# Front phase: two-deep buffers for the per-block ranking state, and a new place for the settling step in the vector engine's chunk loop

A Trainium2 kernel in raw Bass, reviewed for correctness before it was run.

## The reference

~~~python
import numpy as np
import jax
import jax.numpy as jnp
def _softmax(x, axis=-1):
    return jax.nn.softmax(x, axis=axis)
def _gelu(x):
    return jax.nn.gelu(x, approximate=True)
def _silu(x):
    return jax.nn.silu(x)
def _sigmoid(x):
    return jax.nn.sigmoid(x)
def _layernorm(x, axis=-1, eps=1e-05):
    m = jnp.mean(x, axis=axis, keepdims=True)
    v = jnp.var(x, axis=axis, keepdims=True)
    return (x - m) / jnp.sqrt(v + eps)
def _scatter_add(tgt, idx, src, axis=0):
    return tgt.at[idx].add(src)
def _segment_sum(src, seg, n):
    return jax.ops.segment_sum(src, seg, n)
kernel_name = 'mk_gnn_resnorm_d2_gnn_r8_f4b518'
def setup_inputs(seed: int=0):
    np.random.seed(seed)
    _w = jnp.asarray
    def _rec_inputs():
        import jax
        import jax.numpy as jnp
        _gk = jax.random.key(seed)
        x = -1.686e-05 + 1 * jax.random.normal(jax.random.fold_in(_gk, 1), (6250, 160), jnp.float32)
        src = jax.random.randint(jax.random.fold_in(_gk, 2), (100000,), 0, 6250, jnp.int32)
        dst = jax.random.randint(jax.random.fold_in(_gk, 3), (100000,), 0, 6250, jnp.int32)
        _o = jnp.argsort(dst, stable=True)
        src = src[_o]
        dst = dst[_o]
        edge_attr_10 = jax.random.uniform(jax.random.fold_in(_gk, 12), (100000, 10), jnp.float32, 0.0, 1)
        edge_attr_32 = 0.000196303 + 1.00016 * jax.random.normal(jax.random.fold_in(_gk, 13), (100000, 32), jnp.float32)
        edge_attr_4 = -0.000107899 + 1.00008 * jax.random.normal(jax.random.fold_in(_gk, 14), (100000, 4), jnp.float32)
        node_vec1 = -0.00915711 + 0.999674 * jax.random.normal(jax.random.fold_in(_gk, 16), (6250, 1), jnp.float32)
        return (x, src, dst, edge_attr_10, edge_attr_32, edge_attr_4, node_vec1)
    x, src, dst, edge_attr_10, edge_attr_32, edge_attr_4, node_vec1 = _rec_inputs()
    def _L0_gnn_setup():
        import jax, jax.numpy as jnp
        import numpy as np
        MUL0_N, MUL1_N = (64, 32)
        MUL0_E, MUL1_E = (8, 8)
        MUL0_H, MUL1_H = (64, 32)
        N_NODES, N_EDGES = (6250, 100000)
        D_NODE = MUL0_N + 3 * MUL1_N
        D_EDGE = MUL0_E + 3 * MUL1_E
        D_HID = MUL0_H + 3 * MUL1_H
        def _split(x, mul0, mul1):
            s = x[..., :mul0]
            v = x[..., mul0:].reshape(x.shape[0], mul1, 3)
            return (s, v)
        def fctp_messages(x, e, W1, W2, W3, W4):
            xs, xv = _split(x, MUL0_N, MUL1_N)
            es, ev = _split(e, MUL0_E, MUL1_E)
            inv_sqrt2 = 1.0 / np.sqrt(2.0)
            s1 = jnp.einsum('ea,eb,abc->ec', xs, es, W1) * (1.0 / np.sqrt(MUL0_N * MUL0_E))
            s2 = jnp.einsum('eai,ebi,abc->ec', xv, ev, W2) * (1.0 / (np.sqrt(3.0) * np.sqrt(MUL1_N * MUL1_E)))
            out_s = (s1 + s2) * inv_sqrt2
            v1 = jnp.einsum('ea,ebi,abc->eci', xs, ev, W3) * (1.0 / np.sqrt(MUL0_N * MUL1_E))
            v2 = jnp.einsum('eai,eb,abc->eci', xv, es, W4) * (1.0 / np.sqrt(MUL1_N * MUL0_E))
            out_v = (v1 + v2) * inv_sqrt2
            return jnp.concatenate([out_s, out_v.reshape(out_v.shape[0], -1)], axis=-1)
        key = jax.random.key(seed)
        ks = jax.random.split(key, 12)
        node_features = jax.random.normal(ks[0], (N_NODES, D_NODE), dtype=jnp.float32)
        edge_index = jax.random.randint(ks[1], (2, N_EDGES), 0, N_NODES, dtype=jnp.int64)
        edge_attr_tensor = jax.random.normal(ks[2], (N_EDGES, D_EDGE), dtype=jnp.float32)
        node_attr_scalar_raw = jax.random.normal(ks[3], (N_NODES, 1), dtype=jnp.float32)
        W1 = jax.random.normal(ks[4], (MUL0_N, MUL0_E, MUL0_H), dtype=jnp.float32)
        W2 = jax.random.normal(ks[5], (MUL1_N, MUL1_E, MUL0_H), dtype=jnp.float32)
        W3 = jax.random.normal(ks[6], (MUL0_N, MUL1_E, MUL1_H), dtype=jnp.float32)
        W4 = jax.random.normal(ks[7], (MUL1_N, MUL0_E, MUL1_H), dtype=jnp.float32)
        Wm = jax.random.normal(ks[8], (D_HID, D_HID), dtype=jnp.float32) / np.sqrt(D_HID)
        bm = jnp.zeros((D_HID,), dtype=jnp.float32)
        Wu = jax.random.normal(ks[9], (D_NODE + D_HID, D_NODE), dtype=jnp.float32) / np.sqrt(D_NODE + D_HID)
        bu = jnp.zeros((D_NODE,), dtype=jnp.float32)
        return {'node_features': node_features, 'edge_index': edge_index, 'edge_attr_tensor': edge_attr_tensor, 'node_attr_scalar_raw': node_attr_scalar_raw, 'W1': W1, 'W2': W2, 'W3': W3, 'W4': W4, 'Wm': Wm, 'bm': bm, 'Wu': Wu, 'bu': bu}
    _L0_gnn_all = _L0_gnn_setup()
    _L0_gnn_in = {k: v for k, v in _L0_gnn_all.items() if k in ('W1', 'W2', 'W3', 'W4', 'Wm', 'bm', 'Wu', 'bu')}
    del _L0_gnn_all
    def _L1_gnn_setup():
        import jax, jax.numpy as jnp
        import numpy as np
        N_NODES = 6250
        N_EDGES = 100000
        MUL0, MUL1 = (64, 32)
        N_BASIS, N_RADIAL = (10, 100)
        W_NUMEL = 192
        NUM_NEIGHBORS = 16.0
        INV_SQRT3 = np.float32(1.0 / np.sqrt(3.0))
        RELU_GAIN = np.float32(np.sqrt(2.0))
        FAN_L2 = np.float32(np.sqrt(MUL0 + MUL1))
        def _fctp_scalar_attr(x0, x1, a, W0, W1):
            o0 = x0 @ W0 * a * (1.0 / np.sqrt(W0.shape[0]))
            o1 = jnp.einsum('nud,uw->nwd', x1, W1) * a[..., None] * (1.0 / np.sqrt(W1.shape[0]))
            return (o0, o1)
        key = jax.random.key(seed)
        ks = jax.random.split(key, 16)
        return {'node_input': jax.random.normal(ks[0], (N_NODES, MUL0 + 3 * MUL1), jnp.float32), 'node_attr': jnp.ones((N_NODES, 1), jnp.float32), 'edge_attr': jax.random.normal(ks[1], (N_EDGES, 4), jnp.float32), 'edge_length_embedded': jax.random.uniform(ks[2], (N_EDGES, N_BASIS), dtype=jnp.float32), 'W_si0': jax.random.normal(ks[3], (MUL0, MUL0), jnp.float32), 'W_si1': jax.random.normal(ks[4], (MUL1, MUL1), jnp.float32), 'W_l1_0': jax.random.normal(ks[5], (MUL0, MUL0), jnp.float32), 'W_l1_1': jax.random.normal(ks[6], (MUL1, MUL1), jnp.float32), 'W_l2_00': jax.random.normal(ks[7], (MUL0, MUL0), jnp.float32), 'W_l2_10': jax.random.normal(ks[8], (MUL1, MUL0), jnp.float32), 'W_l2_01': jax.random.normal(ks[9], (MUL0, MUL1), jnp.float32), 'W_l2_11': jax.random.normal(ks[10], (MUL1, MUL1), jnp.float32), 'W_fc1': jax.random.normal(ks[11], (N_BASIS, N_RADIAL), jnp.float32), 'W_fc2': jax.random.normal(ks[12], (N_RADIAL, W_NUMEL), jnp.float32), 'edge_src': jax.random.randint(ks[13], (N_EDGES,), 0, N_NODES), 'edge_dst': jax.random.randint(ks[14], (N_EDGES,), 0, N_NODES)}
    _L1_gnn_all = _L1_gnn_setup()
    _L1_gnn_in = {k: v for k, v in _L1_gnn_all.items() if k in ('W_si0', 'W_si1', 'W_l1_0', 'W_l1_1', 'W_l2_00', 'W_l2_10', 'W_l2_01', 'W_l2_11', 'W_fc1', 'W_fc2')}
    del _L1_gnn_all
    return {'x': x, 'src': src, 'dst': dst, 'edge_attr_10': edge_attr_10, 'edge_attr_32': edge_attr_32, 'edge_attr_4': edge_attr_4, 'node_vec1': node_vec1, 'L0_gnn_W1': _L0_gnn_in['W1'], 'L0_gnn_W2': _L0_gnn_in['W2'], 'L0_gnn_W3': _L0_gnn_in['W3'], 'L0_gnn_W4': _L0_gnn_in['W4'], 'L0_gnn_Wm': _L0_gnn_in['Wm'], 'L0_gnn_bm': _L0_gnn_in['bm'], 'L0_gnn_Wu': _L0_gnn_in['Wu'], 'L0_gnn_bu': _L0_gnn_in['bu'], 'L1_gnn_W_si0': _L1_gnn_in['W_si0'], 'L1_gnn_W_si1': _L1_gnn_in['W_si1'], 'L1_gnn_W_l1_0': _L1_gnn_in['W_l1_0'], 'L1_gnn_W_l1_1': _L1_gnn_in['W_l1_1'], 'L1_gnn_W_l2_00': _L1_gnn_in['W_l2_00'], 'L1_gnn_W_l2_10': _L1_gnn_in['W_l2_10'], 'L1_gnn_W_l2_01': _L1_gnn_in['W_l2_01'], 'L1_gnn_W_l2_11': _L1_gnn_in['W_l2_11'], 'L1_gnn_W_fc1': _L1_gnn_in['W_fc1'], 'L1_gnn_W_fc2': _L1_gnn_in['W_fc2']}
def reference(x, src, dst, edge_attr_10, edge_attr_32, edge_attr_4, node_vec1, L0_gnn_W1, L0_gnn_W2, L0_gnn_W3, L0_gnn_W4, L0_gnn_Wm, L0_gnn_bm, L0_gnn_Wu, L0_gnn_bu, L1_gnn_W_si0, L1_gnn_W_si1, L1_gnn_W_l1_0, L1_gnn_W_l1_1, L1_gnn_W_l2_00, L1_gnn_W_l2_10, L1_gnn_W_l2_01, L1_gnn_W_l2_11, L1_gnn_W_fc1, L1_gnn_W_fc2):
    import jax
    import jax.numpy as jnp
    def _L0_gnn_ref(node_features, edge_index, edge_attr_tensor, node_attr_scalar_raw, W1, W2, W3, W4, Wm, bm, Wu, bu):
        import jax, jax.numpy as jnp
        import numpy as np
        MUL0_N, MUL1_N = (64, 32)
        MUL0_E, MUL1_E = (8, 8)
        MUL0_H, MUL1_H = (64, 32)
        N_NODES, N_EDGES = (6250, 100000)
        D_NODE = MUL0_N + 3 * MUL1_N
        D_EDGE = MUL0_E + 3 * MUL1_E
        D_HID = MUL0_H + 3 * MUL1_H
        def _split(x, mul0, mul1):
            s = x[..., :mul0]
            v = x[..., mul0:].reshape(x.shape[0], mul1, 3)
            return (s, v)
        def fctp_messages(x, e, W1, W2, W3, W4):
            xs, xv = _split(x, MUL0_N, MUL1_N)
            es, ev = _split(e, MUL0_E, MUL1_E)
            inv_sqrt2 = 1.0 / np.sqrt(2.0)
            s1 = jnp.einsum('ea,eb,abc->ec', xs, es, W1) * (1.0 / np.sqrt(MUL0_N * MUL0_E))
            s2 = jnp.einsum('eai,ebi,abc->ec', xv, ev, W2) * (1.0 / (np.sqrt(3.0) * np.sqrt(MUL1_N * MUL1_E)))
            out_s = (s1 + s2) * inv_sqrt2
            v1 = jnp.einsum('ea,ebi,abc->eci', xs, ev, W3) * (1.0 / np.sqrt(MUL0_N * MUL1_E))
            v2 = jnp.einsum('eai,eb,abc->eci', xv, es, W4) * (1.0 / np.sqrt(MUL1_N * MUL0_E))
            out_v = (v1 + v2) * inv_sqrt2
            return jnp.concatenate([out_s, out_v.reshape(out_v.shape[0], -1)], axis=-1)
        row, col = (edge_index[0], edge_index[1])
        tp = fctp_messages(node_features[col], edge_attr_tensor, W1, W2, W3, W4)
        messages = tp @ Wm + bm
        agg = jax.ops.segment_sum(messages, row, num_segments=N_NODES)
        upd = jnp.concatenate([node_features, agg], axis=-1) @ Wu + bu
        return node_features + upd
    def _L1_gnn_ref(node_input, node_attr, edge_src, edge_dst, edge_attr, edge_length_embedded, W_si0, W_si1, W_l1_0, W_l1_1, W_l2_00, W_l2_10, W_l2_01, W_l2_11, W_fc1, W_fc2):
        import jax, jax.numpy as jnp
        import numpy as np
        N_NODES = 6250
        N_EDGES = 100000
        MUL0, MUL1 = (64, 32)
        N_BASIS, N_RADIAL = (10, 100)
        W_NUMEL = 192
        NUM_NEIGHBORS = 16.0
        INV_SQRT3 = np.float32(1.0 / np.sqrt(3.0))
        RELU_GAIN = np.float32(np.sqrt(2.0))
        FAN_L2 = np.float32(np.sqrt(MUL0 + MUL1))
        def _fctp_scalar_attr(x0, x1, a, W0, W1):
            o0 = x0 @ W0 * a * (1.0 / np.sqrt(W0.shape[0]))
            o1 = jnp.einsum('nud,uw->nwd', x1, W1) * a[..., None] * (1.0 / np.sqrt(W1.shape[0]))
            return (o0, o1)
        N = node_input.shape[0]
        x0 = node_input[:, :MUL0]
        x1 = node_input[:, MUL0:].reshape(N, MUL1, 3)
        a = node_attr
        h = jax.nn.relu(edge_length_embedded @ W_fc1 * (1.0 / np.sqrt(N_BASIS))) * RELU_GAIN
        w = h @ W_fc2 * (1.0 / np.sqrt(N_RADIAL))
        w0, w1, w2, w3 = (w[:, :64], w[:, 64:128], w[:, 128:160], w[:, 160:192])
        si0, si1 = _fctp_scalar_attr(x0, x1, a, W_si0, W_si1)
        l0, l1 = _fctp_scalar_attr(x0, x1, a, W_l1_0, W_l1_1)
        y0 = l0[edge_src]
        y1 = l1[edge_src]
        e0 = edge_attr[:, :1]
        e1 = edge_attr[:, 1:4]
        m0 = w0 * y0 * e0
        m1 = (w1 * y0)[:, :, None] * e1[:, None, :]
        m2 = (w2 * e0)[:, :, None] * y1
        m3 = w3 * jnp.einsum('eud,ed->eu', y1, e1) * INV_SQRT3
        inv = np.float32(1.0 / np.sqrt(NUM_NEIGHBORS))
        s0 = jax.ops.segment_sum(m0, edge_dst, num_segments=N) * inv
        s1 = jax.ops.segment_sum(m1, edge_dst, num_segments=N) * inv
        s2 = jax.ops.segment_sum(m2, edge_dst, num_segments=N) * inv
        s3 = jax.ops.segment_sum(m3, edge_dst, num_segments=N) * inv
        o0 = (s0 @ W_l2_00 + s3 @ W_l2_10) * a / FAN_L2
        o1 = (jnp.einsum('nud,uw->nwd', s1, W_l2_01) + jnp.einsum('nud,uw->nwd', s2, W_l2_11)) * a[..., None] / FAN_L2
        out0 = si0 + 0.5 * o0
        out1 = si1 + 0.5 * o1
        return jnp.concatenate([out0, out1.reshape(N, 3 * MUL1)], axis=1)
    edge_index = jnp.stack([src, dst])
    x = _layernorm(x + _L0_gnn_ref(x, edge_index, edge_attr_32, node_vec1, L0_gnn_W1, L0_gnn_W2, L0_gnn_W3, L0_gnn_W4, L0_gnn_Wm, L0_gnn_bm, L0_gnn_Wu, L0_gnn_bu), axis=-1)
    x = _layernorm(x + _L1_gnn_ref(x, node_vec1, src, dst, edge_attr_4, edge_attr_10, L1_gnn_W_si0, L1_gnn_W_si1, L1_gnn_W_l1_0, L1_gnn_W_l1_1, L1_gnn_W_l2_00, L1_gnn_W_l2_10, L1_gnn_W_l2_01, L1_gnn_W_l2_11, L1_gnn_W_fc1, L1_gnn_W_fc2), axis=-1)
    return x
_drawn_inputs = setup_inputs
def setup_inputs(seed=0):
    import zlib
    import numpy as np
    out = dict(_drawn_inputs(seed))
    spreads = {'L0_gnn_bm': (0.0, 0.1), 'L0_gnn_bu': (0.0, 0.28)}
    factors = {}
    for name, (base, spread) in spreads.items():
        noise = np.random.default_rng([zlib.crc32(name.encode()), seed]).standard_normal(out[name].shape)
        drawn = base * np.exp(spread * noise) if base else spread * noise
        out[name] = jnp.asarray(drawn.astype(out[name].dtype))
    for name, factor in factors.items():
        out[name] = (out[name] * factor).astype(out[name].dtype)
    return out
~~~

## The kernel before

This version passed the check below.

Parts that the change does not touch are left out, as marked.

~~~python
import math
from contextlib import ExitStack
import concourse.bass as bass
from concourse import mybir
F32 = mybir.dt.float32
I32 = mybir.dt.int32
BF16 = mybir.dt.bfloat16
U8 = mybir.dt.uint8
ALU = mybir.AluOpType
ACT = mybir.ActivationFunctionType
AX = mybir.AxisListType
P = 128
NODES, EDGES = 6250, 100000
BLOCKS = 50
NODE_ROWS = BLOCKS * P
TILES = 784
PAD_NODE = NODES
CHUNK = 16
CHUNKS = TILES // CHUNK
BATCH = 4
BATCHES = TILES // BATCH
ENTRY = 6
FIELD = 8
PAIRS = TILES // 2
WINDOW = 4
SPAN = 40
FAST_BLOCKS = -(-NODES // P)
TPB = 4
BLOCK_EDGES = TPB * P
EDGE_BLOCKS = TILES // TPB
MEAN_NODES = 32
DRIFT = 50
SUB = 42
GROUP = 3 * SUB
GROUPS = -(-NODES // GROUP)
PART = 12
PARTS = NODES // GROUP // PART
TAIL = CHUNK * P
LAP = 3
LAP_NODES = LAP * GROUP
LAP_COLUMNS = 546
LAP_TAIL = LAP_COLUMNS - LAP_NODES
SUM_PARTS = 6
EDGE_PAIRS = -(-EDGES // (2 * P))
MSG = 320
TABLE_ROWS = NODE_ROWS + P
DUMP = NODE_ROWS
S, V, D = 64, 32, 160
ROWS = 18
SLOTS = ROWS * P
LEAST = 14 * P
NB = 32
GW = NB * D
MW = D + 1
RW = D + 2
UW = 384
COPIES = 4
EPS = 1e-5
# ... lines 59 to 114 left out
def build_program(nc, t, out):
    ctx = ExitStack()
    with ctx:
        def sb(name, shape, dt=F32, where=ctx):
            return where.enter_context(nc.sbuf_tensor(name, shape, dt))
        def ps(name, shape, where=ctx):
            return where.enter_context(nc.psum_tensor(name, shape, F32))
        def sem(name, where=ctx):
            return where.enter_context(nc.semaphore(name))
        def dram(name, shape):
            return nc.dram_tensor(name, shape, F32).ap()
# ... lines 126 to 133 left out
        v.length_parts = nc.dram_tensor("length_parts", (30, TILES * P + TAIL), BF16).ap()
        v.ring_places = nc.dram_tensor("ring_places", (1, BATCHES * ENTRY), I32).ap()
        v.near_rows = nc.dram_tensor("near_rows", (1, TILES * P), U8).ap()
# ... lines 137 to 153 left out
        v.bucket = sb("bucket", [P, BLOCKS * CHUNK])
        v.before = sb("before", [P, P])
        v.earlier = sb("earlier", [P, CHUNK, CHUNK])
        v.held = [sb(f"held{k}", [P, FAST_BLOCKS]) for k in range(2)]
# ... lines 158 to 176 left out
        v.spread_ready, v.root_ready, v.part_ready, v.fast_stores = [sem(f"f_{name}") for name in ("spread_ready", "root_ready", "part_ready", "fast_stores")]
        layer1_edges(nc, t, v, out)
        layer1_nodes(nc, t, v, out)
def front_phase(nc, t, v):
    with ExitStack() as local:
        sb = lambda name, shape, dt=F32: v.sb(name, shape, dt, local)
        sem = lambda name: v.sem(name, local)
        TAIL_ROWS = SLOTS - LEAST
        LEAD = 3
        RANK_LEAD = 2
        CLEARED_AT_ONCE = 2
        CLEAR_PIECES = -(-FAST_BLOCKS // CLEARED_AT_ONCE)
        TAILS_CLEAR = CLEAR_PIECES + 4
        TILE_RING = 16
        SLOT_SETS = 4
        SET = 8
        SPREADS = 3
        IDS_RING = 3
        UNIT = NB // 2
        UNITS = 2 * FAST_BLOCKS
        RING = 5
        RING_QUADS = RING * UNIT
        WRAP = WINDOW - 1
        PARTS6 = 6
        ring = sb("quad_ring", [P, RING_QUADS + WRAP, D])
        work = sb("front_work", [P, 64 * P])
        features = [work[:, 4 * P * h:4 * P * h + 4 * P].rearrange("p (a b) -> p a b", b=P) for h in range(4)]
        spread = [work[:, 16 * P * (1 + g):16 * P * (2 + g)].rearrange("p (j e) -> p j e", j=WINDOW) for g in range(SPREADS)]
        opening = work[:, 16 * P:64 * P]
        grid = opening[0:CHUNKS, 0:16 * P].bitcast(I32).rearrange("c (j e) -> c j e", j=CHUNK)
        falls = opening[0:CHUNKS, 16 * P:32 * P]
        near = opening[0:CHUNKS, 32 * P:36 * P].bitcast(U8).rearrange("c (j e) -> c j e", j=CHUNK)
        tile_first = v.src_col[:].bitcast(I32)
        bucket_int = work[:, 0:TILES].bitcast(I32)
        local_int = work[:, 8 * P:8 * P + TILES].bitcast(I32)
        ids = [sb(f"near_ids{n}", [P, CHUNK * P], U8) for n in range(IDS_RING)]
        message = sb("message", [P, TILE_RING, RW])
        slots_now = [sb(f"slots_now{g}", [P, SET], I32) for g in range(SLOT_SETS)]
        wa, wb = sb("w_first", [P, 512]), sb("w_second", [P, 256])
        alone = [[sb(f"x_alone{k}{m}", [P, P]) for m in range(4)] for k in range(2)]
        g = [sb(f"g{k}", [P, NB, D]) for k in range(2)]
        hot, count = sb("r_hot", [P, FAST_BLOCKS, CHUNK]), sb("r_count", [P, FAST_BLOCKS])
        ties, tied = sb("r_ties", [P, CHUNK, CHUNK]), sb("r_tied", [P, CHUNK])
        picked, ahead, place = sb("r_picked", [P, CHUNK, FAST_BLOCKS]), sb("r_ahead", [P, CHUNK]), sb("r_place", [P, CHUNK])
        full, spare_row = sb("r_full", [P, CHUNK]), sb("spare_row", [P, CHUNK])
        zeros = sb("zeros", [P, TAIL_ROWS * RW // P])
        fc1_all = sb("fc1_all", [96, 100])
        fc1_part = [sb(f"fc1_part{n}", [96, 100], BF16) for n in range(3)]
        next_first = sb("next_first", [CHUNKS, 1], I32)
        fall = sb("fall", [CHUNKS, 4])
        misfit = sb("misfit", [FAST_BLOCKS, 6])
        held_early = sb("held_early", [P, FAST_BLOCKS])
        course = sb("course", [P, EDGE_BLOCKS])
        origin = sb("origin", [1, EDGE_BLOCKS])
        steps = sb("steps", [P, EDGE_BLOCKS])
        beyond = sb("beyond", [P, 2, EDGE_BLOCKS])
        excess = sb("excess", [P, 2])
        entry = sb("entry", [CHUNKS, CHUNK // BATCH, ENTRY], I32)
        long = sb("long", [CHUNKS, CHUNK])
        fourth = sb("fourth", [CHUNKS, 4, CHUNK // 2])
        small = sb("small", [CHUNKS, 8, CHUNK])
        least, most, base, over, quad = (small[:, n, :] for n in range(5))
        lowest, highest = sb("lowest", [CHUNKS, CHUNK]), sb("highest", [CHUNKS, CHUNK])
        turns = sb("turns", [CHUNKS, 1, 20])
        laps = sb("laps", [CHUNKS, CHUNK, 20])
        ints = sb("ints", [CHUNKS, 3, CHUNK], I32)
        chunk = sb("chunk", [CHUNKS, 1])
        quarter = sb("quarter", [P, 1], I32)
        quarter_f = sb("quarter_f", [P, 1])
        bank = [v.ps(f"g_bank{k}", [P, 512], local) for k in range(8)]
        p_pair, p_unit, p_rank = bank[0:4], bank[4:7], bank[7]
        weights_in, sources_in, filled, apart = sem("weights_in"), sem("sources_in"), sem("filled"), sem("apart")
        weights_scaled = sem("weights_scaled")
        FILLED = 9
        G_CLEARED = FILLED + 2
        LATE_CLEARED = G_CLEARED + 5
        x_in = [sem(f"x_in{k}") for k in range(2)]
        g_out = [sem(f"g_out{k}") for k in range(2)]
        units_full, units_taken = sem("units_full"), sem("units_taken")
        v.counted = counted = sem("r_counted")
        ranks_full, held_ready, rank_chain, tie_chain = sem("ranks_full"), sem("held_ready"), sem("r_rank_chain"), sem("r_tie_chain")
        loaded, scaled, fc1_split, merged, cleared = sem("loaded"), sem("scaled"), sem("fc1_split"), sem("merged"), sem("cleared")
        grid_in, firsts_in, iotas, chain_sem = sem("grid_in"), sem("firsts_in"), sem("iotas"), sem("w_chain")
        tables_ready, tables_out, near_ready = sem("tables_ready"), sem("tables_out"), sem("near_ready")
# ... lines 261 to 271 left out
        with nc.Block() as block:
# ... lines 273 to 278 left out
            def _(pool):
# ... lines 280 to 288 left out
                pool.iota(v.dump_before[:], [[0, P]], base=DUMP, channel_multiplier=1,
                          allow_small_or_imprecise_dtypes=True).then_inc(filled, 1)
                pool.memset(v.before[:], 1.0).then_inc(filled, 1)
                pool.memset(v.earlier[:], 1.0).then_inc(filled, 1)
                pool.wait_ge(filled, 5)
                pool.affine_select(out=v.ident[:], in_=v.ident[:], compare_op=ALU.not_equal, fill=1.0,
                                   base=0, pattern=[[-1, P]], channel_multiplier=1).then_inc(filled, 1)
                pool.affine_select(out=v.dump_before[:], in_=v.dump_before[:], compare_op=ALU.is_gt, fill=0.0,
                                   base=0, pattern=[[-1, P]], channel_multiplier=1).then_inc(filled, 1)
                pool.affine_select(out=v.before[:], in_=v.before[:], compare_op=ALU.is_gt, fill=0.0,
                                   base=0, pattern=[[1, P]], channel_multiplier=-1).then_inc(filled, 1)
                pool.affine_select(out=v.earlier[:], in_=v.earlier[:], compare_op=ALU.is_gt, fill=0.0,
# ... lines 301 to 330 left out
        STARTS_AT = 6
        assert len(late_loads) <= CHUNKS - 8
        with nc.Block(no_gpsimd_drain=True) as block:
# ... lines 334 to 421 left out
                pool.wait_ge(tables_out, 32)
                pool.dma_start(v.places[:], v.ring_places).then_inc(tables_out, 16)
                for n, cleared_now in enumerate((zeros[:], fc1_all[:], v.w_post[:], v.w_nodes[:], v.w_tail[32:64, :])):
                    pool.wait_ge(filled, G_CLEARED + n)
                    pool.memset(cleared_now, 0.0).then_inc(filled, 1)
                unrolled(pool, TILES, CHUNK, (0, scatter))
            @block.tensor
            def _(pe):
                words = {}
                OF_RING = "a place is a quad between 0 and UNITS * UNIT less the ring's laps before it, a column 0 or D"
                def load_words(batch):
                    if batch >= BATCHES:
                        return
                    words[batch] = nc.values_load_multi_w_load_instructions(
                        v.places[:, ENTRY * batch:ENTRY * batch + BATCH], [mybir.EngineType.PE], min_val=0, max_val=2 ** 17 - 1,
                        skip_runtime_bounds_check_because="a word is a place and, FIELD bits up, a place or a column")[1]
                def unit(b, j):
                    if b >= FAST_BLOCKS:
                        return
                    n = b * PARTS6 + j
                    xs, into = alone[b % 2], p_unit[n % len(p_unit)]
                    if n == 0:
                        pe.wait_ge(weights_scaled, 4)
                    if j == 0:
                        pe.wait_ge(x_in[b % 2], b // 2 * 64 + 64)
                    if n >= len(p_unit):
                        pe.wait_ge(units_taken, n - len(p_unit) + 1)
                    if j < 4:
                        last = pe.matmul(into[:], xs[j][:], wa[:], start=True, stop=True)
                    else:
                        m = 2 * (j - 4)
                        pe.matmul(into[:, 0:256], xs[m][:], wb[:], start=True, stop=True)
                        last = pe.matmul(into[:, 256:512], xs[m + 1][:], wb[:], start=True, stop=True)
                    last.then_inc(units_full, 1)
                def rank(b):
                    if b >= FAST_BLOCKS:
                        return
                    pe.wait_ge(counted, b + 1)
                    if b:
                        pe.wait_ge(held_ready, b)
                        pe.wait_ge(rank_chain, b * 7)
                    pe.matmul(p_rank[:, 0:FAST_BLOCKS], v.before[:], count[:], start=True, stop=False)
                    pe.matmul(p_rank[:, 0:FAST_BLOCKS], v.ones[:], v.held[b % 2][:], start=False, stop=True).then_inc(ranks_full, 1)
                def expand(i, k):
                    pair = i * (CHUNK // 2) + k
                    batch, bank_now = pair // 2, p_pair[pair % len(p_pair)]
                    if pair == 0:
                        pe.wait_ge(tables_out, 48)
                        load_words(0)
                        for u in range(2):
                            pe.wait_ge(quads_in[u], 16)
                    if pair == 4:
                        pe.wait_ge(quads_in[2], 16)
                    if k % 4 == 0 and pair:
                        u = i * 2 + k // 4 + 2
                        if u == RING - 1:
                            pe.wait_ge(quads_in[0], 32)
                        if u < UNITS:
                            pe.wait_ge(quads_in[u % RING], (u // RING + 1) * (32 if u % RING == 0 else 16))
                    if pair % 2 == 1:
                        load_words(batch + 1)
                    pe.wait_ge(built, batch + 1)
                    if pair >= len(p_pair):
                        pe.wait_ge(copied, pair - len(p_pair) + 1)
                    for n in range(2):
                        q = pair % 2 * 2 + n
                        slot = nc.s_assert_within(words[batch][q] & (2 ** FIELD - 1), 0, RING_QUADS - 1, skip_runtime_bounds_check_because=OF_RING)
                        for j in range(WINDOW - 1):
                            pe.matmul(bank_now[:, n * D:n * D + D], spread[batch % SPREADS][:, j, q * P:q * P + P],
                                      ring[:, bass.ds(slot + j, 1), :].rearrange("p a b -> p (a b)"), start=(n == 0 and j == 0), stop=False)
                    m = pair % 2
                    slot = nc.s_assert_within(words[batch][2 * m] >> FIELD, 0, RING_QUADS + WRAP - 1, skip_runtime_bounds_check_because=OF_RING)
                    column = nc.s_assert_within(words[batch][2 * m + 1] >> FIELD, 0, D, skip_runtime_bounds_check_because=OF_RING)
                    pe.matmul(bank_now[:, bass.ds(column, D)], spread[batch % SPREADS][:, WINDOW - 1, m * P:m * P + P],
                              ring[:, bass.ds(slot, 1), :].rearrange("p a b -> p (a b)"), start=False, stop=True).then_inc(expanded, 1)
                def produce(i, k):
                    if k < PARTS6:
                        unit(i + LEAD, k)
                    elif k == PARTS6:
                        rank(i + RANK_LEAD)
                for b in range(LEAD):
                    for j in range(PARTS6):
                        unit(b, j)
# ... lines 505 to 514 left out
                for m, (m0, m1) in enumerate(((0, P), (P, MW))):
                    pe.matmul(bank[1 + m][0:m1 - m0, 0:D], v.wm_t[:, 0, m0:m1], v.wu_bot[:, 0, :], start=True, stop=False)
                    last = pe.matmul(bank[1 + m][0:m1 - m0, 0:D], v.wm_t[0:32, 1, m0:m1], v.wu_bot[0:32, 1, :], start=False, stop=True)
                last.then_inc(merged, 1)
                pe.wait_ge(excess_ready, 1)
                pe.wait_ge(misfit_ready, 1)
                pe.matmul(violations[0:1, 0:1], chunk[:, 0:1], v.ones[0:CHUNKS, 0:1], start=True, stop=False)
                pe.matmul(violations[0:1, 0:1], misfit[:, 3:4], v.ones[0:FAST_BLOCKS, 0:1], start=False, stop=True).then_inc(violations_summed, 1)
                for k in range(2):
                    pe.matmul(bank[5][0:1, 8:9], excess[:, k:k + 1], v.ones[:, 0:1], start=(k == 0), stop=False)
                pe.matmul(bank[5][0:1, 8:9], fall[:, 2:3], v.ones[0:CHUNKS, 0:1], start=False, stop=True).then_inc(violations_summed, 1)
            @block.scalar
            def _(act):
# ... lines 528 to 603 left out
            def _(dve):
# ... lines 605 to 669 left out
                    tables.link(dve.tensor_tensor(fourth[:, 2, :], of_pair[:, :, 0], of_pair[:, :, 1], ALU.mult))
                    tables.link(dve.tensor_reduce(fourth[:, 3, 0:1], fourth[:, 2, :], AX.X, ALU.add))
                    tables.link(dve.tensor_reduce(chunk[:, 0:1], small[:, 7, :], AX.X, ALU.add))
                    tables.link(dve.tensor_tensor(chunk[:, 0:1], chunk[:, 0:1], fourth[:, 3, 0:1], ALU.add))
                def block_bases():
                    dve.wait_ge(firsts_in, 16)
                    tables.step(dve.tensor_copy(v.block_base[:, 1:], tile_first.rearrange("p (b j) -> p b j", j=TPB)[:, 1:, 0]))
                    tables.link(dve.memset(v.block_base[:, 0:1], 0.0))
                    tables.step(dve.tensor_tensor(v.sum_column[:], v.block_base[0:1, :], origin[:], ALU.subtract))
                    tables.step(dve.tensor_tensor(steps[:, 0:EDGE_BLOCKS - 1], v.block_base[:, 1:], v.block_base[:, 0:EDGE_BLOCKS - 1], ALU.subtract))
                    tables.step(dve.tensor_scalar(steps[:, EDGE_BLOCKS - 1:], v.block_base[:, EDGE_BLOCKS - 1:], -1.0, float(NODES - 1), ALU.mult, ALU.add))
                    tables.link(dve.tensor_tensor(course[:], course[:], v.block_base[:], ALU.subtract))
                    tables.step(dve.tensor_scalar(beyond[:, 0, :], steps[:], float(SUB - 1), None, ALU.is_gt, ALU.add, accum_out=excess[:, 0:1]))
                    tables.link(dve.tensor_tensor(course[:], course[:], course[:], ALU.mult))
                    dve.tensor_scalar(beyond[:, 1, :], course[:], float(DRIFT * DRIFT), None, ALU.is_gt, ALU.add, accum_out=excess[:, 1:2]).then_inc(excess_ready, 1)
                def weights():
                    dve.wait_ge(loaded, 16 * len(late_loads))
                    dve.tensor_copy(v.src_col[:], v.src_int[:])
                    dve.tensor_copy(v.dst_col[:], v.dst_int[:])
                    for weight, k in ((v.w_nodes[0:S, 0:128], 1.0 / math.sqrt(S)), (v.w_nodes[S:P, 128:320], 1.0 / math.sqrt(V)),
                                      (v.w_out0, 0.125 / math.sqrt(96.0)), (v.w_out1, 0.125 / math.sqrt(96.0)),
                                      (v.fc1, math.sqrt(2.0 / 10.0)), (v.fc2, 0.1),
                                      (fc1_all, math.sqrt(2.0 / 10.0)), (v.w_post, 0.125 / math.sqrt(96.0))):
                        whole = weight[:, :]
                        dve.tensor_scalar(whole, whole, k, None, ALU.mult).then_inc(scaled, 1)
                    dve.wait_ge(scaled, 8)
                    dve.tensor_scalar(v.fc2[:, 160:192], v.fc2[:, 160:192], 1.0 / math.sqrt(3.0), None, ALU.mult)
                def weight_parts():
                    dve.tensor_copy(fc1_part[0][:], fc1_all[:]).then_inc(fc1_split, 1)
                    for n in range(1, 3):
                        dve.wait_ge(fc1_split, 2 * n - 1)
                        dve.tensor_tensor(fc1_all[:], fc1_all[:], fc1_part[n - 1][:], ALU.subtract).then_inc(fc1_split, 1)
                        dve.wait_ge(fc1_split, 2 * n)
                        dve.tensor_copy(fc1_part[n][:], fc1_all[:]).then_inc(fc1_split, 1)
                    dve.wait_ge(fc1_split, 5)
                    for n in range(3):
                        dve.tensor_copy(v.fc1_parts[32 * n:32 * n + 32, :], fc1_part[n][32 * n:32 * n + 32, :])
                def tally(b):
                    if b >= FAST_BLOCKS:
                        return
                    own = v.bucket[:, b * CHUNK:b * CHUNK + CHUNK]
                    if b:
                        dve.wait_ge(rank_chain, b * 5)
                    chain = Chain(dve, tie_chain, b * 7)
                    chain.step(dve.tensor_tensor(hot[:], own.unsqueeze(1).broadcast_to([P, FAST_BLOCKS, CHUNK]),
                                                 v.count_row[:, 0:FAST_BLOCKS].unsqueeze(2).broadcast_to([P, FAST_BLOCKS, CHUNK]), ALU.is_equal))
                    chain.link(dve.tensor_tensor(ties[:], own.unsqueeze(2).broadcast_to([P, CHUNK, CHUNK]),
                                                 own.unsqueeze(1).broadcast_to([P, CHUNK, CHUNK]), ALU.is_equal))
                    dve.tensor_reduce(count[:], hot[:], AX.X, ALU.add).then_inc(counted, 1)
                    chain.link(dve.tensor_tensor(ties[:], ties[:], v.earlier[:], ALU.mult))
                    for w in (8, 4, 2):
                        chain.link(dve.tensor_tensor(ties[:, :, 0:w], ties[:, :, 0:w], ties[:, :, w:2 * w], ALU.add))
                    chain.step(dve.tensor_tensor(tied[:], ties[:, :, 0:1].rearrange("p a b -> p (a b)"), ties[:, :, 1:2].rearrange("p a b -> p (a b)"), ALU.add))
                    assert chain.n == 7
                def settle_places(b):
                    if not 0 <= b < FAST_BLOCKS:
                        return
                    k = b % 2
                    chain = Chain(dve, rank_chain, b * 7)
                    dve.wait_ge(ranks_full, b + 1)
                    dve.wait_ge(tie_chain, b * 7 + 7)
                    dve.wait_ge(counted, b + 1)
                    dve.tensor_tensor(v.held[1 - k][:], v.held[k][:], count[:], ALU.add).then_inc(held_ready, 1)
                    if b == TAILS_CLEAR:
                        dve.tensor_copy(held_early[:], v.held[k][:])
                    chain.link(dve.tensor_tensor(picked[:], hot[:].rearrange("p a t -> p t a"),
                                                 p_rank[:, 0:FAST_BLOCKS].unsqueeze(1).broadcast_to([P, CHUNK, FAST_BLOCKS]), ALU.mult))
                    chain.link(dve.tensor_reduce(ahead[:], picked[:], AX.X, ALU.add))
                    chain.link(dve.tensor_tensor(place[:], ahead[:], tied[:], ALU.add))
                    at = slice(b * CHUNK, b * CHUNK + CHUNK)
                    chain.step(dve.tensor_scalar(full[:], place[:], float(SLOTS), 1.0e6, ALU.is_ge, ALU.mult))
                    chain.link(dve.scalar_tensor_tensor(ahead[:], v.bucket[:, at], float(SLOTS), place[:], ALU.mult, ALU.add))
                    chain.link(dve.tensor_tensor(ahead[:], ahead[:], full[:], ALU.max))
                    chain.step(dve.scalar_tensor_tensor(v.slot[:, at], spare_row[:], float(b * CHUNK * P), ahead[:], ALU.add, ALU.min))
                    assert chain.n == 7
                def build(i, h):
                    batch = i * 4 + h
                    if h % 2 == 0:
                        if h == 0:
                            dve.wait_ge(rank_chain, (i + 1) * 7)
                        if batch * BATCH >= SLOT_SETS * SET:
                            dve.wait_ge(copied, (batch * BATCH - SLOT_SETS * SET + SET + TILE_RING) // 2)
                        dve.tensor_copy(slots_now[batch // 2 % SLOT_SETS][:], v.slot[:, batch * BATCH:batch * BATCH + SET]).then_inc(slots_taken, 1)
                    dve.wait_ge(features_spread, batch + 1)
                    dve.wait_ge(ids_in[i % IDS_RING], i // IDS_RING * 16 + 16)
                    if batch >= SPREADS:
                        dve.wait_ge(expanded, (batch - SPREADS + 1) * 2)
                    flat = features[h].rearrange("p a b -> p (a b)")
                    nodes = ids[i % IDS_RING][:, h * 4 * P:h * 4 * P + 4 * P]
                    longer = nc.values_load_multi_w_load_instructions(
                        v.places[:, ENTRY * batch + BATCH:ENTRY * batch + ENTRY], [mybir.EngineType.DVE], min_val=0, max_val=P,
                        skip_runtime_bounds_check_because="a tile's first edge in its pair is 0 or P")[1]
                    for j in range(WINDOW - 1):
                        dve.scalar_tensor_tensor(spread[batch % SPREADS][:, j, :], nodes, v.quarter_node[:, j:j + 1], flat, ALU.is_equal, ALU.mult)
                    for m in range(2):
                        edges = bass.ds(longer[m] + 2 * P * m, P)
                        last = dve.scalar_tensor_tensor(spread[batch % SPREADS][:, WINDOW - 1, m * P:m * P + P], nodes[:, edges],
                                                        v.quarter_node[:, WINDOW - 1:WINDOW], flat[:, edges], ALU.is_equal, ALU.mult)
                    last.then_inc(built, 1)
                side = {STARTS_AT: block_bases, STARTS_AT + 1: misfits, len(late_loads) + 3: weights, len(late_loads) + 5: weight_parts}
                def between(i, h):
                    if h == 0:
                        settle_places(i + RANK_LEAD - 1)
                    if h == 1:
                        tally(i + RANK_LEAD)
                    if h == 3 and i in side:
                        side[i]()
                dve.memset(message[:, :, D:MW], 1.0).then_inc(ones_set, 1)
                positions()
                nears()
                buckets()
                dve.wait_ge(apart, 4)
                tally(0)
                steps_down()
                settle_places(0)
                tally(1)
                tables.settle()
                dve.wait_ge(tables_out, 32)
                dve.wait_ge(tables_out, 48)
                unrolled(dve, BATCHES, 4, (0, build), (0, between))
                sums = Chain(dve, chain_sem, tables.n)
                dve.wait_ge(held_summed, 1)
                sums.step(dve.tensor_scalar(misfit[:, 0:1], bank[0][0:FAST_BLOCKS, 16:17], float(SLOTS), 0.0, ALU.subtract, ALU.max))
                sums.link(dve.tensor_scalar(misfit[:, 1:2], bank[0][0:FAST_BLOCKS, 16:17], -1.0, float(LEAST), ALU.mult, ALU.add))
                sums.link(dve.tensor_scalar(misfit[:, 2:3], misfit[:, 1:2], 0.0, None, ALU.max))
                sums.link(dve.tensor_scalar(misfit[:, 4:5], bank[0][0:FAST_BLOCKS, 17:18], float(LEAST), 0.0, ALU.subtract, ALU.max))
                sums.link(dve.tensor_tensor(misfit[:, 5:6], misfit[:, 0:1], misfit[:, 2:3], ALU.add))
                dve.tensor_tensor(misfit[:, 3:4], misfit[:, 5:6], misfit[:, 4:5], ALU.add).then_inc(misfit_ready, 1)
                dve.wait_ge(merged, 1)
                dve.tensor_copy(v.wmu_a[:], bank[1][:, 0:D])
                dve.tensor_copy(v.w_tail[0:33, :], bank[2][0:33, 0:D])
                dve.wait_ge(violations_summed, 1)
                dve.tensor_scalar(v.scattered_order[:], bank[0][0:1, 0:1], 0.0, None, ALU.is_gt)
                dve.wait_ge(violations_summed, 2)
                dve.tensor_scalar(v.unblocked_order[:], bank[5][0:1, 8:9], 0.0, None, ALU.is_gt)
def normalise(dve, act_wait, chain, raw, stats, outs, signal, passed):
    chain.link(dve.bn_stats(stats[:, 0:6], raw))
    dve.sem_inc(passed, 1)
    chain.link(dve.bn_aggr(stats[:, 6:8], stats[:, 0:6]))
    dve.tensor_scalar_add(stats[:, 8:9], stats[:, 7:8], EPS).then_inc(signal, 1)
    act_wait()
    chain.link(dve.reciprocal(stats[:, 10:11], stats[:, 9:10]))
    for out_view, in_view in outs:
        chain.step(dve.tensor_scalar(out_view, in_view, stats[:, 6:7], stats[:, 10:11], ALU.subtract, ALU.mult))
    chain.settle()
def layer0(nc, t, v):
    with ExitStack() as local:
        U = COPIES
        N = 4
# ... lines 819 to 823 left out
        work = v.sb("work", [P, 64 * P], F32, local)
        hot = [work[:, ROWS * P * k:ROWS * P * (k + 1)].rearrange("p (j n) -> p j n", n=P) for k in range(2)]
        same = work[:, 0:4 * P].rearrange("p (a b) -> p a b", b=P)
        scratch = work[:, 4 * P:8 * P].rearrange("p (a b) -> p a b", b=P)
        targets = work[:, 8 * P:12 * P].bitcast(I32).rearrange("p (a b) -> p a b", b=P)
        total = work[:, 12 * P:12 * P + U * MW].rearrange("p (a b) -> p a b", b=MW)
        PIECES = 16
        SPLIT_LEAD = 3
        PIECE = 10 * (TILES * P + TAIL) // P // PIECES
# ... lines 833 to 865 left out
        STEPS = 5
# ... lines 867 to 891 left out
        with nc.Block() as block:
# ... lines 893 to 926 left out
            def slow_sync(sp):
# ... lines 928 to 938 left out
                sp.sem_inc(sums_full, N)
                nodes_sync(sp, False)
            @block.sync
            def _(sp):
# ... lines 943 to 986 left out
            def nodes_vector(dve, fast):
# ... lines 988 to 1001 left out
                def select(i, k):
# ... lines 1003 to 1006 left out
                    for g in range(3):
# ... lines 1008 to 1012 left out
                        part = slice(6 * g, 6 * g + 6)
                        dve.tensor_tensor(hot[k % 2][:, part, :], v.count_row[:].unsqueeze(1).broadcast_to([P, 6, P]),
                                          placed_rows[k][:, part, RW - 1:RW].broadcast_to([P, 6, P]), ALU.is_equal).then_inc(chosen, 1)
                def measure(i, k):
# ... lines 1017 to 1057 left out
            def slow_vector(dve):
# ... lines 1059 to 1062 left out
                with dve.Fori(0, TILES // U) as i:
                    for k in range(U):
# ... lines 1065 to 1077 left out
                        dve.tensor_reduce(msg[:, k, 0:D], rows[k % 2].rearrange("p b c -> p c b"), AX.X, ALU.add).then_inc(messages, 1)
                nodes_vector(dve, False)
            @block.vector
            def _(dve):
                choose(dve, v.scattered_order, fast_vector, slow_vector)
            def nodes_tensor(pe, fast):
                def sum_rows(i, k):
                    b = i * N + k
                    pe.wait_ge(sums_turned, b + 1)
                    for j in range(ROWS):
                        if j % 6 == 0:
                            pe.wait_ge(chosen, 3 * b + j // 6 + 1)
                        last = pe.matmul(p_agg[k % 2], hot[k % 2][:, j, :], placed_rows[k][:, j, 0:MW], start=(j == 0), stop=(j == ROWS - 1))
                    last.then_inc(agg_full, 1)
                def turn_sums(i, k):
# ... lines 1093 to 1109 left out
                    pe.wait_ge(raw_chain, b * 3 + 3 * N - 5)
                    pe.matmul(p_h[k % 2], x_main[k][:], v.wu_main[:], start=True, stop=False)
                def update(i, k):
                    pe.wait_ge(sums_turned, i * N + k + 3)
                    pe.matmul(p_h[k % 2], at_a[k][:], v.wmu_a[:], start=False, stop=False)
                    pe.matmul(p_h[k % 2], tail[k][:], v.w_tail[:], start=False, stop=True).then_inc(h_full, 1)
                def turn_xn(i, k):
                    b = i * N + k
# ... lines 1118 to 1134 left out
            def slow_tensor(pe):
# ... lines 1136 to 1141 left out
                pe.wait_ge(totals, totals_before + TILES)
                nodes_tensor(pe, False)
            @block.tensor
            def _(pe):
# ... lines 1146 to 1190 left out
            def slow_scalar(act):
                with act.Fori(0, TILES // U) as i:
                    for k in range(U):
# ... lines 1194 to 1196 left out
                        act.copy(total[:, k, :], summed[k][:, 0:MW]).then_inc(totals, 1)
                nodes_scalar(act, False)
            @block.scalar
            def _(act):
                choose(act, v.scattered_order, fast_scalar, slow_scalar)
def layer1_edges(nc, t, v, out):
    with ExitStack() as local:
        U = COPIES
# ... lines 1205 to 1212 left out
        R = 12
        Y_RING = 16
        HIDDEN_RING = 3
        LOADED = 2
        LOAD_RING = 4
        LOADS = EDGE_BLOCKS // LOADED
        COLUMNS = 4
# ... lines 1220 to 1276 left out
        CLEARS = 16 * COPIES * (TABLE_ROWS // P // 3)
        STEPS = 5
        BPP = TPB // 2
        WHOLE = NODES // GROUP
        LAST = slice(PARTS * PART, GROUPS)
# ... lines 1282 to 1307 left out
        with nc.Block() as block:
# ... lines 1309 to 1525 left out
            def fast_tensor(pe):
# ... lines 1527 to 1545 left out
                def add_up(b, c):
# ... lines 1547 to 1554 left out
                    def level(j):
                        r = (2 * pair + j) % R
                        return pe.matmul(p_acc[b % 2][0:3 * SUB, 0:D], f_hot[:, r, 0:3, :].rearrange("p s n -> p (s n)"), f_msg[:, r, 0, :], start=False, stop=False)
                    if c == 0:
                        turned(0)
# ... lines 1560 to 1576 left out
                def combine(g):
# ... lines 1578 to 1583 left out
                    elif g:
                        pe.wait_ge(end_dve, g * 6 - 4)
                    pe.matmul(into[0:GROUP, 0:128], part(0), v.w_post[:, 0:128], start=True, stop=False)
                    pe.matmul(into[0:GROUP, 0:96], part(1), v.w_post[:, 128:224], start=False, stop=False)
                    pe.matmul(into[0:GROUP, 0:128], part(2), v.w_post[:, 224:352], start=False, stop=False)
                    pe.matmul(into[0:GROUP, 128:D], part(3), v.w_post[:, 352:384], start=False, stop=False)
                    pe.matmul(into[0:GROUP, 128:D], part(4), v.w_post[:, 384:416], start=False, stop=False)
                    pe.matmul(into[0:GROUP, 0:S], part(5), v.w_post[:, 416:480], start=False, stop=True).then_inc(combined, 1)
                unrolled(pe, EDGE_PAIRS, BPP, (14, hide), (10, radial), (8, add_up), (6, block_end(turn)), (2, group_end(combine)))
            def slow_tensor(pe):
# ... lines 1594 to 1676 left out
def layer1_nodes(nc, t, v, out):
    with ExitStack() as local:
# ... lines 1679 to 1691 left out
        STEPS = 6
        LOADS = COPIES
        FULL = NODES // P
# ... lines 1695 to 1777 left out
def kernel(**inputs):
# ... lines 1779 to 1788 left out
    EP = TILES * P
    EB = EP + TAIL
# ... lines 1791 to 1818 left out
    arrays = {f"in_{k}": np.ascontiguousarray(w) for k, w in arrays.items()}
    nc = bacc.Bacc("TRN2", target_bir_lowering=False, num_devices=1)
    t = {k[3:]: nc.dram_tensor(k, w.shape, mybir.dt.from_np(w.dtype), kind="ExternalInput").ap() for k, w in arrays.items()}
    out = nc.dram_tensor("out_0", (NODES, D), F32, kind="ExternalOutput").ap()
# ... lines 1823 to 1825 left out
~~~

## The change

The ranking of edges per node block is loosened so that the tally of block b+1 no longer has to follow the settling of block b. The one-hot table, its counts and the tie offsets each get two buffers chosen by block parity, and the one-hot table becomes bf16 so that two copies take the space of one. In each chunk `tally(i + 2)` now runs after the second build and `settle_places(i + 1)` after the third, which gives the tensor engine's rank matmul longer to finish before the vector engine waits for it.

~~~diff
--- before.py
+++ after.py
@@ -214,10 +214,11 @@
         slots_now = [sb(f"slots_now{g}", [P, SET], I32) for g in range(SLOT_SETS)]
         wa, wb = sb("w_first", [P, 512]), sb("w_second", [P, 256])
         alone = [[sb(f"x_alone{k}{m}", [P, P]) for m in range(4)] for k in range(2)]
         g = [sb(f"g{k}", [P, NB, D]) for k in range(2)]
-        hot, count = sb("r_hot", [P, FAST_BLOCKS, CHUNK]), sb("r_count", [P, FAST_BLOCKS])
-        ties, tied = sb("r_ties", [P, CHUNK, CHUNK]), sb("r_tied", [P, CHUNK])
+        hots = [sb(f"r_hot{k}", [P, FAST_BLOCKS, CHUNK], BF16) for k in range(2)]
+        counts = [sb(f"r_count{k}", [P, FAST_BLOCKS]) for k in range(2)]
+        ties, tied_of = sb("r_ties", [P, CHUNK, CHUNK]), [sb(f"r_tied{k}", [P, CHUNK]) for k in range(2)]
         picked, ahead, place = sb("r_picked", [P, CHUNK, FAST_BLOCKS]), sb("r_ahead", [P, CHUNK]), sb("r_place", [P, CHUNK])
         full, spare_row = sb("r_full", [P, CHUNK]), sb("spare_row", [P, CHUNK])
         zeros = sb("zeros", [P, TAIL_ROWS * RW // P])
         fc1_all = sb("fc1_all", [96, 100])
@@ -459,9 +460,9 @@
                     pe.wait_ge(counted, b + 1)
                     if b:
                         pe.wait_ge(held_ready, b)
                         pe.wait_ge(rank_chain, b * 7)
-                    pe.matmul(p_rank[:, 0:FAST_BLOCKS], v.before[:], count[:], start=True, stop=False)
+                    pe.matmul(p_rank[:, 0:FAST_BLOCKS], v.before[:], counts[b % 2][:], start=True, stop=False)
                     pe.matmul(p_rank[:, 0:FAST_BLOCKS], v.ones[:], v.held[b % 2][:], start=False, stop=True).then_inc(ranks_full, 1)
                 def expand(i, k):
                     pair = i * (CHUNK // 2) + k
                     batch, bank_now = pair // 2, p_pair[pair % len(p_pair)]
@@ -707,10 +708,11 @@
                 def tally(b):
                     if b >= FAST_BLOCKS:
                         return
                     own = v.bucket[:, b * CHUNK:b * CHUNK + CHUNK]
-                    if b:
-                        dve.wait_ge(rank_chain, b * 5)
+                    hot, count, tied = hots[b % 2], counts[b % 2], tied_of[b % 2]
+                    if b >= 2:
+                        dve.wait_ge(rank_chain, (b - 1) * 7)
                     chain = Chain(dve, tie_chain, b * 7)
                     chain.step(dve.tensor_tensor(hot[:], own.unsqueeze(1).broadcast_to([P, FAST_BLOCKS, CHUNK]),
                                                  v.count_row[:, 0:FAST_BLOCKS].unsqueeze(2).broadcast_to([P, FAST_BLOCKS, CHUNK]), ALU.is_equal))
                     chain.link(dve.tensor_tensor(ties[:], own.unsqueeze(2).broadcast_to([P, CHUNK, CHUNK]),
@@ -724,8 +726,9 @@
                 def settle_places(b):
                     if not 0 <= b < FAST_BLOCKS:
                         return
                     k = b % 2
+                    hot, count, tied = hots[k], counts[k], tied_of[k]
                     chain = Chain(dve, rank_chain, b * 7)
                     dve.wait_ge(ranks_full, b + 1)
                     dve.wait_ge(tie_chain, b * 7 + 7)
                     dve.wait_ge(counted, b + 1)
@@ -767,12 +770,12 @@
                                                         v.quarter_node[:, WINDOW - 1:WINDOW], flat[:, edges], ALU.is_equal, ALU.mult)
                     last.then_inc(built, 1)
                 side = {STARTS_AT: block_bases, STARTS_AT + 1: misfits, len(late_loads) + 3: weights, len(late_loads) + 5: weight_parts}
                 def between(i, h):
-                    if h == 0:
-                        settle_places(i + RANK_LEAD - 1)
                     if h == 1:
                         tally(i + RANK_LEAD)
+                    if h == 2:
+                        settle_places(i + RANK_LEAD - 1)
                     if h == 3 and i in side:
                         side[i]()
                 dve.memset(message[:, :, D:MW], 1.0).then_inc(ones_set, 1)
                 positions()
~~~

## The check

The check is the build for the chip, then a run in the instruction-level simulator with its race detector on. The run must end, and the outputs must be finite and agree with the reference within bounds. The ways it can end:

A. it passes
B. a data race: two accesses to the same memory (SBUF, PSUM or DRAM) that nothing orders, a PSUM bank conflict among them
C. a semaphore race: a wait that different increments can meet, or an increment or clear that is not ordered with a wait and can change what the wait sees
D. deadlock or hang: instructions wait on each other for ever, whether the build finds the cycle, the simulator stops, or the run times out
E. NaN or inf turns up in an output or on the way
F. wrong values: finite, but they differ from the reference by more than the check allows
G. a read of memory that was never written or still holds another tile's data, or an access out of bounds
H. the build refuses the kernel: no space, an operand or instruction that the hardware rules do not allow, or a check of the builder such as low-precision accumulation
I. the chip stops the program with an error

## The review, before the run

`Chain` is not shown. Its use implies that `link` increments and then waits, while `step` only increments. The seven-step asserts fit this reading.

**Order on the vector engine.** The prologue is tally(0), settle(0), tally(1). Chunk i then runs build 0, build 1, tally(i+2), build 2, settle(i+1), build 3. Both calls return for blocks of 49 and above.

**hots, counts, tied_of.** tally(b) overwrites parity b%2, last used by block b-2.
- It waits `rank_chain >= (b - 1) * 7`, which is every step of settle(b-2).
- The rank(b-2) matmul read `counts[b % 2]`. settle(b-2) waited `ranks_full >= b - 1`, so that read is over.
- The reduce in tally(b-2) read `hot`. settle(b-2) waited `counted >= b - 1`.
- The `held` add of settle(b-2) also read the counts. It precedes the awaited chain steps on the same engine, as it did before the change.
- The tensor side uses `counts[b % 2]`, and settle uses `hots[k]`, `counts[k]`, `tied_of[k]` with k = b%2. The parities agree.

**ties (least trusted).** This buffer stays single. Previously settle(b-1), with `wait_ge(tie_chain, b * 7)`, stood between the last read of `ties` in tally(b-1) and its rewrite in tally(b). Now only settle(b-2) stands there, and it waits for the older block.
- In steady state settle(b-2) still waits on later instructions of the same engine, so the read has finished.
- For tally(2) there is no such wait. After the `tied` step of tally(1) come two builds and one `hot` step, then the write.
- This is write after read on one engine. The Trainium skill's TensorE page calls the vector queue strict FIFO, and its VectorE page says the next op waits for the pipe to empty.
- Data are safe. Only a detector that demands a semaphore for same-engine write after read would object.

**p_rank and held.** rank(b) still waits `held_ready >= b` and `rank_chain >= b * 7`, so bank 7 is not rewritten while `picked` is computed. The `held` ping-pong is ordered through `ranks_full` as before.

**Scratch.** `ahead`, read by the unawaited slot step, is rewritten by settle(i+1) only after build(i,0) waited `rank_chain >= (i + 1) * 7`.

**Deadlock.** settle(i+1) at (i,2) needs rank(i+1), issued at pair 6 of chunk i-1.
- That rank needs tally(i+1) and settle(i), from steps 1 and 2 of chunk i-1, and builds through (i-1,3). All are earlier.
- rank(i+2) at pair 6 of chunk i needs settle(i+1), which precedes build(i,3). The build waits on `expanded` trail by three batches.
- The last settle(48) at (47,2) needs rank(48) from chunk 46. No cycle exists.

**Semaphores.** `counted` may now stand one block past rank's wait, and `tie_chain` past settle's wait. All increments come from one in-order engine, and `built` already runs ahead in the same way. Chain offsets b*7 remain exact: tally(2) waits for 16 after 14 + 2 increments.

**Numerics and types.** `hot` holds only 0 and 1, exact in bf16. The reduce writes fp32, so no low-precision sum arises. `picked` multiplies bf16 SBUF by fp32 PSUM, with one PSUM input and an fp32 output. The matmul operand `counts` stays fp32.

**Space.** `hots` takes 2 × 784 × 2 = 3136 bytes per partition, equal to the old fp32 table. The second count and tied buffers add 196 + 64 = 260 bytes. The visible front tiles come to about 169 KB, with perhaps 40 KB of lasting ones (partly hidden) against about 213 KB usable, so the margin is small but probably enough.

**Names.** `hot`, `count` and `tied` are rebound in both functions. A use in left-out lines would fail the build, but nothing shown suggests one.

Chances: A 66%, B 17%, C 3%, D 2%, E 1%, F 3%, G 1%, H 6%, I 1%.

Forecast: A

## The result

The version failed with a data race.

~~~text
RaceCondition: Single-core race (core 0)
WRITE(r_ties) without proper synchronization with prior op READ(r_ties) which is DVE instruction #77, but this WRITE is only synchronized with DVE instructions through #76.
Prior Instruction I-38410 : DVE TensorTensor wait:S[r_tie_chain]>=13 out=[dt.float32@r_tied1_set:[[16, 128], [1, 16]]] in=[dt.float32@r_ties_set:[[256, 128], [16, 16]], dt.float32@r_ties_set+1:[[256, 128], [16, 16]]] op=AluOpType.add  update:S[r_tie_chain]++1
Current Instruction I-38472 : DVE TensorTensor out=[dt.float32@r_ties_set:[[256, 128], [1, 256]]] in=[dt.float32@bucket_set+32:[[800, 128], [1, 16], [0, 16]], dt.float32@bucket_set+32:[[800, 128], [0, 16], [1, 16]]] op=AluOpType.is_equal  update:S[r_tie_chain]++1
~~~

## The repair

A later version passed the same check. Against the failing version:

~~~diff
--- before.py
+++ after.py
@@ -704,18 +704,20 @@
                         dve.tensor_copy(fc1_part[n][:], fc1_all[:]).then_inc(fc1_split, 1)
                     dve.wait_ge(fc1_split, 5)
                     for n in range(3):
                         dve.tensor_copy(v.fc1_parts[32 * n:32 * n + 32, :], fc1_part[n][32 * n:32 * n + 32, :])
                 def tally(b):
                     if b >= FAST_BLOCKS:
                         return
                     own = v.bucket[:, b * CHUNK:b * CHUNK + CHUNK]
                     hot, count, tied = hots[b % 2], counts[b % 2], tied_of[b % 2]
+                    if b:
+                        dve.wait_ge(tie_chain, b * 7)
                     if b >= 2:
                         dve.wait_ge(rank_chain, (b - 1) * 7)
                     chain = Chain(dve, tie_chain, b * 7)
                     chain.step(dve.tensor_tensor(hot[:], own.unsqueeze(1).broadcast_to([P, FAST_BLOCKS, CHUNK]),
                                                  v.count_row[:, 0:FAST_BLOCKS].unsqueeze(2).broadcast_to([P, FAST_BLOCKS, CHUNK]), ALU.is_equal))
                     chain.link(dve.tensor_tensor(ties[:], own.unsqueeze(2).broadcast_to([P, CHUNK, CHUNK]),
                                                  own.unsqueeze(1).broadcast_to([P, CHUNK, CHUNK]), ALU.is_equal))
                     dve.tensor_reduce(count[:], hot[:], AX.X, ALU.add).then_inc(counted, 1)
                     chain.link(dve.tensor_tensor(ties[:], ties[:], v.earlier[:], ALU.mult))
~~~

## Why

The fault is a write to `ties` that no semaphore orders after the last read of `ties` in the tally before it.

The message fixes the trip. The current instruction reads `bucket_set+32`, and `own` starts at `b * CHUNK`, so b is 2. It is the first `ties` write of `tally(2)`. The prior instruction writes `r_tied1`, the odd buffer, and waits for `r_tie_chain` at 13. `tally(1)` starts its chain at 7: the `hot` step makes 8, the first `ties` write 9, the multiply by `v.earlier` 10, and the three halving adds 11, 12 and 13. So it is the `tied` step of `tally(1)`. It reads columns 0 and 1 of `ties` and raises `tie_chain` to 14.

That last entry is a `chain.step`. By its use, and by the printed waits, a step does not wait for its own increment. The vector engine therefore knows of everything up to the last halving add, the instruction just before, and not of the `tied` add. This agrees with #76 known and #77 not.

From there to the write, the printed code has `tables.settle()` and two waits on `tables_out`, which concern other semaphores, then build (0,0), build (0,1) and the opening of `tally(2)`.
- Build (0,0) waits `rank_chain` for 7, which is `settle_places(0)`, placed before `tally(1)`.
- `tally(2)` waits `rank_chain` for (2 - 1) * 7 = 7, the same block.
- The `hot` step of `tally(2)` raises `tie_chain` to 15, and nothing waits for that before the write.

None of these covers the value 14.

Before the change two lines covered it. `settle_places(1)` ran at h == 0 of chunk 0, ahead of `tally(2)`, with `dve.wait_ge(tie_chain, b * 7 + 7)`, which is 14. And `tally(2)` waited `rank_chain` for 2 * 5 = 10, which only steps of `settle_places(1)` can supply. The change moved the settling to h == 2, after `tally(2)`, and relaxed the second wait to an older block. `hot`, `count` and `tied` got two buffers; `ties` stayed single.

By the code only b = 2 is exposed. `settle_places(0)` waits `tie_chain` for 7 before `tally(1)`. For b of 3 and more, `tally(b)` waits for all of `settle_places(b - 2)`, which stands after `tally(b - 1)` on the same engine. This takes a wait on a later instruction of that engine to cover the earlier ones, as the tool's wording "through #76" suggests. The run shows one report, so it does not prove that the other trips were clean.

The repair adds two lines to `tally`: `if b:` and `dve.wait_ge(tie_chain, b * 7)`. For b = 2 the wait is 14, the increment of the very instruction that reads `ties`. This is a real order between reader and writer, so it cures the fault under the detector's rule and does not hide it. It cannot hang, since all 7b increments come from earlier tallies on the same engine. For b = 1 it repeats a wait already made.

These two lines are the whole repair. The bf16 `hots`, the doubled buffers, the moved settling and the relaxed `rank_chain` wait all stand in the version that passed. Giving `ties` two buffers by parity should also work, for 1,024 more bytes per partition: `tally(2)` would then overwrite the buffer of `tally(0)`, whose last read `settle_places(0)` has waited for. That is not run.

## On a chip

Probably only the checker objects: the printed code puts at least twelve vector instructions (six in build (0,0), five in build (0,1), one `hot` step) between the read and the write, on a queue that the Trainium skill's TensorE page describes as strict FIFO. The VectorE page's measured stale reads concern a read after a write and vanished with one intervening vector instruction; it measures no write after a read between two instructions, and no chip run is shown.

## The review in hindsight

The review found the place and chose another letter. It called `ties` least trusted and wrote "For tally(2) there is no such wait", which is the reported pair.

The review wrote "Data are safe. Only a detector that demands a semaphore for same-engine write after read would object." As a statement about the chip that may well hold. The step that went wrong is the next one: the check runs with a race detector, so the question was what that detector counts as order, and the review chose A without settling it. It took queue order and the pipe flush as enough. The passage it relied on also says that a next op which is not held starts earlier.

The code pointed to the answer. The vector engine waits on its own semaphores in many places: `dve.wait_ge(tie_chain, b * 7 + 7)` in `settle_places`, the `rank_chain` wait in `tally`, every `chain.link`. In the old order such a wait, for 14, stood between this read and this write. Removing it with nothing in its place should have put B above A, not at 17%.

The parities, the deadlock trace and the space count agree with the version that passed, which adds one wait and changes no buffer and no order of steps. The steady-state argument for b of 3 and more agrees with the code, but the repair waits there too, so the passing run does not test it alone.

## What to carry to other kernels

When a change moves a step earlier or later, or relaxes a wait, list every buffer that the old wait protected, including those that were not doubled, and find the new wait for each. Work the first trips with numbers: here, by the code, the steady state was covered by a wait on a later instruction and only block 2 was open. The race detector of this check did not take program order on the vector engine as order: a write after a read there needs a wait that covers the reader, or an explicit drain, between the two. A last step whose increment nobody had yet waited for was the gap here.
